# A change to a kernel

A Trainium2 kernel in raw Bass. Each change is traced through the code before it is run; then its result is given, and at the end why.

## The inputs

From the reference program:

~~~python
kernel_name = 'mk_hybrid_d1_jaxref_r8_67dea5'
~~~

The reference program's inputs, by name, type and shape:

~~~text
L0_attn_a_x: float32 [8, 512, 128]
L0_attn_a_Wi: float32 [128, 512]
L0_attn_a_bi: float32 [512]
L0_attn_a_Wx: float32 [256, 384]
L0_attn_a_bx: float32 [384]
L0_attn_a_Wdt: float32 [64, 256]
L0_attn_a_bdt: float32 [256]
L0_attn_a_A_log: float32 [256, 64]
L0_attn_a_Dp: float32 [256]
L0_attn_a_Wo: float32 [256, 128]
L0_attn_a_bo: float32 [128]
L0_attn_a_gamma: float32 [128]
L0_attn_a_beta: float32 [128]
L0_attn_b_Lambda_re: float32 [64]
L0_attn_b_Lambda_im: float32 [64]
L0_attn_b_B: float32 [64, 128, 2]
L0_attn_b_C: float32 [128, 64, 2]
L0_attn_b_D: float32 [128]
L0_attn_b_log_step: float32 [64, 1]
L0_ffn_Wg: float32 [128, 8]
L0_ffn_W1: float32 [8, 128, 256]
L0_ffn_W2: float32 [8, 128, 256]
L0_ffn_W3: float32 [8, 256, 128]
~~~

## The kernel

This version passes the check below. Parts that the changes do not touch are left out, as marked.

~~~python
from contextlib import ExitStack
import concourse.bass as bass
from concourse import mybir
ALU = mybir.AluOpType
ACT = mybir.ActivationFunctionType
F32 = mybir.dt.float32
BF16 = mybir.dt.bfloat16
I32 = mybir.dt.int32
AX_X = mybir.AxisListType.X
NB, L, D = 8, 512, 128
DI, NS = 256, 64
E, HID = 8, 256
TT = L // 128
PAIRS = DI // 2
HALF = PAIRS // 2
QUADS, PER_QUAD = 4, 16
EPS = 1e-5
LOWEST = -1e30
DUOS, DUO_HALF = PAIRS // 2, PAIRS // 4
D_RING, W_RING, H_RING = 2, 3, 4
CHUNKS, PER_CHUNK = 4, 4
SUM_AT = 6
Y_LAG = 4
WEIGH_LAG, SUM_LAG = 3, 6
ACT_LAG, TANH_LAG = 3, 2
PI = 3.141592653589793
MOE_AT = {1: 26, 2: 103}
QUARTER_SLOTS = 11
FIRST_LATE_TILE, FIRST_LATE_OUTPUT = 9, 3
LATE_OUTPUTS = {3: 0, 4: 8, 5: 12, 6: 16, 7: 20}
def tile_at(j):
    return QUARTER_SLOTS * j // 4
def is_late_tile(m, j):
    return m == 2 and j >= FIRST_LATE_TILE
def is_late_output(m, e):
    return m == 2 and e >= FIRST_LATE_OUTPUT
def tile_slot(m, j):
    at = MOE_AT[m] + tile_at(j)
    return max(0, at - PAIRS) if is_late_tile(m, j) else at
def output_slot(m, e):
    return LATE_OUTPUTS[e] if is_late_output(m, e) else MOE_AT[m] + max(tile_at(2 * e + 1) + 1 + Y_LAG, 7 if e == 0 else 0)
S5_AT = output_slot(1, E - 1) + SUM_LAG - 3
GATES_AT, RES_AT = 24, 36
PRE_AT = 68
SETUP_AT = PRE_AT + 10
SETUP_ROWS_AT = PRE_AT + 9
MATRICES_AT = PRE_AT + 40
SCALE_AT = 52
LN_AT = [PRE_AT - 6, 7, 16, S5_AT, MOE_AT[2] - 8]
RSTD_LAG, NORM_LAG = 6, 6
ROUTE = 14
FIRST_LOADS, PROJECTION_LOADS, LATE_LOADS, EXPERT_LOADS = 6, 13, 12, 3
GAP_TILE = 2
KINDS = ("late", "post", "pre")
PE_STEPS = [
    (5, "post", "Y", "z"), (MOE_AT[1] - 2, "post", "Y", "x1T"), (MOE_AT[1], "post", "Y", "lg1"),
    (S5_AT + 6, "post", "Y", "uT"), (S5_AT + 8, "post", "H", "P1"), (S5_AT + 8, "post", "Y", "P2"),
    (S5_AT + 14, "post", "H", "s5"), (S5_AT + 17, "post", "Y", "s5t"),
    (MOE_AT[2] - 2, "post", "Y", "x3T"), (MOE_AT[2], "post", "Y", "lg2"),
] + [(PRE_AT + _n, "pre", _b, _name) for _n, _b, _name in (
    (0, "H", "xnT"), (2, "G", "in0"), (3, "H", "in1"), (6, "G", "in2"), (7, "H", "in3"), (10, "G", "stepsB"),
    (13, "G", "C0"), (14, "H", "C1"), (16, "G", "dt0"), (24, "H", "dt1"))]
for _m in MOE_AT:
    for _j in range(2 * E):
        PE_STEPS.append((tile_slot(_m, _j), "late" if is_late_tile(_m, _j) else "post", "H", f"h{_m}_{_j}"))
        PE_STEPS.append((tile_slot(_m, _j) + 1, "late" if is_late_tile(_m, _j) else "post", "G", f"g{_m}_{_j}"))
    for _e in range(E):
        PE_STEPS.append((output_slot(_m, _e), "late" if is_late_output(_m, _e) else "post", "Y", f"y{_m}_{_e}"))
PE_STEPS.sort(key=lambda s: (s[0], KINDS.index(s[1])))
SLOT = {name: slot for slot, _, _, name in PE_STEPS}
BANK = {name: bank for _, _, bank, name in PE_STEPS}
def tiles_in(m, late):
    return [j for j in range(2 * E) if is_late_tile(m, j) == late]
def outputs_in(m, late):
    return [e for e in range(E) if is_late_output(m, e) == late]
def tile_of(k):
    return k // HALF, (k % HALF) // QUADS, k % QUADS
def before_in_ring(duo, ring):
    return duo - ring if duo >= ring else max(d for d in range(DUOS) if d % ring == duo % ring) - DUOS
def moe_pe(m, late):
    return sorted(([] if late else [(MOE_AT[m], "lg", 0)]) + [(SLOT[f"h{m}_{j}"], "h", j) for j in tiles_in(m, late)]
                  + [(SLOT[f"g{m}_{j}"], "g", j) for j in tiles_in(m, late)]
                  + [(SLOT[f"y{m}_{e}"], "y", e) for e in outputs_in(m, late)], key=lambda s: s[0])
def moe_v(m, late):
    return sorted([(SLOT[f"h{m}_{j}"] + 1, "h", j) for j in tiles_in(m, late)]
                  + [(SLOT[f"g{m}_{j}"] + 1, "g", j) for j in tiles_in(m, late)], key=lambda s: s[0])
def moe_act(m, late):
    return sorted([(SLOT[f"h{m}_{j}"] + TANH_LAG, "h", j) for j in tiles_in(m, late)]
                  + [(SLOT[f"y{m}_{e}"] + WEIGH_LAG + n, "y", 2 * e + n) for e in outputs_in(m, late) for n in range(2)],
                  key=lambda s: s[0])
class Turn:
    def __init__(self, b, pre, post, late, pres, posts, lates):
        self.b, self.on, self.done = b, {"pre": pre, "post": post, "late": late}, {"pre": pres, "post": posts, "late": lates}
        self.pre, self.post, self.late = pre, post, late
    def begin(self, bank):
        kinds = [s[1] for s in PE_STEPS if s[2] == bank]
        return 1 + sum((self.done[kind] * kinds.count(kind) for kind in KINDS[1:]), self.done["late"] * kinds.count("late"))
    def before(self, name):
        bank = BANK[name]
        return self.begin(bank) + [s[3] for s in PE_STEPS if s[2] == bank and self.on[s[1]]].index(name)
def both(one, other):
    left = [[next(g), g] for g in (one, other)]
    while left:
        first = min(left, key=lambda n: n[0])
        yield first[0]
        first[0] = next(first[1], None)
        left = [n for n in left if n[0] is not None]
def known(n, below):
    return isinstance(n, int) and n < below
def weave(pair, tasks):
    todo = [[t, next(t, None)] for t in tasks]
    for slot in range(PAIRS if pair else 0):
        pair(slot)
        for t in todo:
            while t[1] is not None and t[1] <= slot:
                t[1] = next(t[0], None)
    while any(t[1] is not None for t in todo):
        t = min((t for t in todo if t[1] is not None), key=lambda t: t[1])
        t[1] = next(t[0], None)
def hybrid_kernel(nc, x, Wi, bi, Wx, bx, Wdt, bdt, A_log, Dp, Wo, bo, gamma, beta, Lre, Lim, SB, SC, SD, log_step,
                  Wg, W1, W2, W3, c_ident, c_sel, c_wsum, c_rev, u_rows, out):
    d_rows = nc.dram_tensor("d_rows", (NB, DI, L), F32, kind="Internal").ap()
    b_rows = nc.dram_tensor("b_rows", (NB, NS, L), F32, kind="Internal").ap()
    with ExitStack() as ctx:
        def sb(name, shape, dt=F32):
            return ctx.enter_context(nc.sbuf_tensor(name, shape, dt))
        def sem(name):
            return ctx.enter_context(nc.semaphore(name))
        wi = sb("wi", [128, 2 * DI]); wx = sb("wx", [128, 2, 2 * NS + DI])
        wdt = sb("wdt", [NS, DI]); wo = sb("wo", [128, 2, D]); wg = sb("wg", [128, E])
        w1 = sb("w1", [128, E, HID]); w2 = sb("w2", [128, E, HID]); w3 = sb("w3", [128, E, 2, D])
        ident = sb("ident", [128, 128])
        wsum = sb("wsum", [128, 32])
        rev = sb("rev", [128, E])
        hbi = sb("hbi", [128, 4]); bxs = sb("bxs", [128, 1]); bxc = sb("bxc", [128, 2])
        bdts = sb("bdts", [128, 2]); dps_ = sb("dps_", [128, 2]); bcs = sb("bcs", [128, 3, D])
        one_col = sb("one_col", [128, 1]); mhalf = sb("mhalf", [128, TT]); minus = sb("minus", [128, TT]); eps = sb("eps", [128, TT])
        al = sb("al", [128, 2 * QUADS, PER_QUAD]); nega = al
        s5p = sb("s5p", [128, 3]); s5w = sb("s5w", [128, 32]); s5i = sb("s5i", [128, 1], I32)
        mb = sb("mb", [128, 2, 128]); mc = sb("mc", [128, 2, 128])
        cosT = sb("cosT", [128, L]); sinT = sb("sinT", [128, L]); rT = sb("rT", [128, L]); sdt = sb("sdt", [128, 1])
        xnew = sb("xnew", [128, TT, D]); xn = sb("xn", [128, TT, D]); xnT = sb("xnT", [128, L])
        th = sb("th", [128, 2, L]); vh = sb("vh", [128, 2, L]); spa, du, dl = th, th, vh
        xs = sb("xs", [128, 2, L]); sres = sb("sres", [128, 2, L])
        steps_and_b = sb("steps_and_b", [128, L]); cm = sb("cm", [128, 2, L])
        dr = sb("dr", [128, 2, QUADS, L]); ur = sb("ur", [128, 2, QUADS, L]); br = sb("br", [128, PER_QUAD, L])
        cg = sb("cg", [128, 2, L]); xd = sb("xd", [128, 2, L]); resa = sb("resa", [128, TT, D])
        w = sb("w", [128, W_RING, 2, L]); h = sb("h", [128, H_RING, 2, L])
        y3 = sb("y3", [128, 2, L])
        z = sb("z", [128, TT, D]); x1 = sb("x1", [128, TT, D]); x2 = sb("x2", [128, TT, D]); nrm = sb("nrm", [128, TT, D]); nT = sb("nT", [128, L])
        bst = sb("bst", [128, 5, TT, 6]); bag = sb("bag", [128, 5, TT, 2]); var = sb("var", [128, 5, TT]); rs = sb("rs", [128, 5, TT]); nm = sb("nm", [128, 5, TT])
        yk = sb("yk", [128, TT, D]); rt = sb("rt", [128, 6, TT, E]); rc = sb("rc", [128, 4, TT])
        tq = sb("tq", [128, 2, L]); sq = sb("sq", [128, 2, L]); aq = sb("aq", [128, 4, L])
        rows, ones1 = aq[0:1, 0, 0:3 * D].rearrange("a (n c) -> a n c", n=3), aq[0:1, 1, 0:128]
        sbt, sct = z[0:NS, 0:2, :].rearrange("p a c -> p (a c)").rearrange("p (h j) -> p h j", j=2), z[:, 2, :].rearrange("p (n j) -> p n j", j=2)
        bb, cc = nrm[0:NS, :, :], x1[:, 0:2, :].rearrange("p j (c n) -> p j c n", c=2)
        zt = [tq[:, 0, :], tq[:, 1, :], sq[:, 0, :], sq[:, 1, :]]
        yT = zt[2]
        banks = {n: ctx.enter_context(nc.psum_tensor("bank" + n, [128, 512], F32)) for n in "HGY"}
        da = [ctx.enter_context(nc.psum_tensor(f"da{j}", [128, 2, 512], F32)) for j in range(D_RING)]
        ys = ctx.enter_context(nc.psum_tensor("ys", [128, 512], F32))
        filled = {n: sem("filled" + n) for n in "HGY"}
        drained = {n: sem("drained" + n) for n in "HGY"}
        first_loads = sem("first_loads"); loads = sem("loads"); late_loads = sem("late_loads"); expert_loads = sem("expert_loads"); halved = sem("halved"); x_in = sem("x_in"); residual_in = sem("residual_in"); x_out = sem("x_out")
        ones_ready = sem("ones_ready"); angles_ready = sem("angles_ready"); matrices_ready = sem("matrices_ready")
        setup_done = sem("setup_done"); outputs_scaled = sem("outputs_scaled"); setup_chain = sem("setup_chain"); rows_spread = sem("rows_spread")
        matrices_turned = sem("matrices_turned"); setup_a = sem("setup_a"); diagonal_a = sem("diagonal_a")
        steps_stored = [sem("steps_stored0"), sem("steps_stored1")]; inputs_stored = [sem("inputs_stored0"), sem("inputs_stored1")]; b_stored = sem("b_stored")
        delta_in = [sem("delta_in0"), sem("delta_in1")]; input_in = [sem("input_in0"), sem("input_in1")]
        b_in = [sem(f"b_in{c}") for c in range(CHUNKS)]
        decay_ready = sem("decay_ready"); product_ready = sem("product_ready")
        scanned = sem("scanned"); summed = sem("summed"); ys_taken = sem("ys_taken")
        gate_ready = sem("gate_ready"); skip_ready = sem("skip_ready"); direct_ready = sem("direct_ready"); c_ready = sem("c_ready"); res_ready = sem("res_ready")
        stats_ready = [sem(f"stats_ready{k}") for k in range(5)]; moments_ready = [sem(f"moments_ready{k}") for k in range(5)]
        rstd_ready = [sem(f"rstd_ready{k}") for k in range(5)]; normed = [sem(f"normed{k}") for k in range(5)]
        tanh_ready = sem("tanh_ready"); biased_ready = sem("biased_ready"); abs_ready = sem("abs_ready"); relu_ready = sem("relu_ready"); exp_ready = sem("exp_ready"); log_ready = sem("log_ready")
        inputs_ready = sem("inputs_ready")
        sums_gated = sem("sums_gated"); scaled_ready = sem("scaled_ready"); x1_ready = sem("x1_ready"); shifted_ready = sem("shifted_ready")
        gap_ready = sem("gap_ready"); gap_tanh_ready = sem("gap_tanh_ready"); routed = sem("routed")
        hidden_tanh_ready = sem("hidden_tanh_ready"); weighted = sem("weighted"); added = sem("added")
        sin_ready = sem("sin_ready"); turned_ready = sem("turned_ready"); diagonal_scanned = sem("diagonal_scanned"); real_ready = sem("real_ready")
        block = ctx.enter_context(nc.Block())
        def turns(eng, pre_a, scan, post, late, first=()):
            weave(None, [pre_a(Turn(-1, True, False, False, 0, 0, 0))] + list(first))
            scan(Turn(0, True, False, False, 1, 0, 0))
            scan(Turn(1, True, True, False, 2, 0, 0))
            with eng.Fori(2, NB - 1) as b:
                scan(Turn(b, True, True, True, b + 1, b - 1, b - 2))
            scan(Turn(NB - 1, False, True, True, NB, NB - 2, NB - 3))
            t = Turn(NB, False, True, True, NB, NB - 1, NB - 2)
            weave(None, [late(t), post(t)])
            weave(None, [late(Turn(NB + 1, False, False, True, NB, NB, NB - 1))])
        def tasks_of(t, pre_a, post, late):
            return ([late(t)] if t.late else []) + ([post(t)] if t.post else []) + ([pre_a(t)] if t.pre else [])
        @block.sync
        def _(sp):
            def load(signal, dst, src):
                sp.dma_start(dst, src).then_inc(signal, 16)
            load(x_in, xnew[:, :, :], x[0].rearrange("(a p) c -> p a c", p=128))
            load(first_loads, ident[:, :], c_ident)
            load(first_loads, wi[:, :], Wi)
            load(loads, wx[:, :, :], Wx.rearrange("(k p) n -> p k n", p=128))
# ... lines 203 to 215 left out
            def store_b(t):
                i = t.b + 1
                sp.wait_ge(drained[BANK["stepsB"]], t.before("stepsB") + 1)
                sp.nop(nofuse=True)
                sp.dma_start(b_rows[i], steps_and_b[NS:2 * NS, :]).then_inc(b_stored, 16)
            def rows_of(rows_, i, half):
                return rows_[i, 128 * half:128 * half + 128, :]
            def store_steps(t, half):
                i = t.b + 1
                sp.wait_ge(drained[BANK[f"dt{half}"]], t.before(f"dt{half}") + 1)
                sp.nop(nofuse=True)
                sp.dma_start(rows_of(d_rows, i, half).rearrange("(i q) t -> q i t", q=QUADS), dl[:, half, :]).then_inc(steps_stored[half], 16)
            def store_inputs(t, half):
                i = t.b + 1
                sp.wait_ge(inputs_ready, 2 * i + half + 1)
                sp.nop(nofuse=True)
                sp.dma_start(rows_of(u_rows, i, half).rearrange("(i q) t -> q i t", q=QUADS), du[:, half, :]).then_inc(inputs_stored[half], 16)
            def spread_rows(rows_, i, half, dst, landed):
                src = rows_of(rows_, i, half).rearrange("(i q) t -> i (q t)", q=QUADS)
                sp.dma_start(dst[:, half, :, :].rearrange("p q t -> p (q t)"), src.unsqueeze(1).to_broadcast([32, QUADS, QUADS * L])).then_inc(landed[half], 16)
            def load_steps(i, half):
                sp.wait_ge(steps_stored[half], 16 * i + 16)
                sp.nop(nofuse=True)
                if not known(i, 1):
                    sp.wait_ge(decay_ready, PAIRS * (i - 1) + HALF * (half + 1))
                    sp.nop(nofuse=True)
                spread_rows(d_rows, i, half, dr, delta_in)
            def load_inputs(i, half):
                sp.wait_ge(inputs_stored[half], 16 * i + 16)
                sp.nop(nofuse=True)
                if not known(i, 1):
                    sp.wait_ge(product_ready, DUOS * (i - 1) + DUO_HALF * (half + 1))
                    sp.nop(nofuse=True)
                spread_rows(u_rows, i, half, ur, input_in)
            def load_b(i, chunk):
                sp.wait_ge(b_stored, 16 * i + 16)
                sp.nop(nofuse=True)
                if not known(i, 1):
                    sp.wait_ge(product_ready, DUOS * (i - 1) + DUO_HALF + 2 * PER_CHUNK * (chunk + 1))
                    sp.nop(nofuse=True)
                src = b_rows[i].rearrange("(j n) t -> j (n t)", j=QUADS)[:, PER_CHUNK * chunk * L:PER_CHUNK * (chunk + 1) * L]
                sp.dma_start(br[:, PER_CHUNK * chunk:PER_CHUNK * (chunk + 1), :].rearrange("p n t -> p (n t)"),
                             src.unsqueeze(0).to_broadcast([32, QUADS, PER_CHUNK * L])).then_inc(b_in[chunk], 16)
            def pre_a(t):
                i = t.b + 1
                first = known(t.b, 0)
                if not first:
                    yield PRE_AT - 14
                    sp.wait_ge(normed[0], 4 * i)
                    sp.nop(nofuse=True)
                    sp.dma_start(xnew[:, :, :], x[i].rearrange("(a p) c -> p a c", p=128)).then_inc(x_in, 16)
                yield SLOT["stepsB"] + 4
                store_b(t)
                yield HALF + 18
                load_b(i, 0)
                yield SLOT["dt1"] + 10
                store_steps(t, 0)
                store_inputs(t, 0)
                yield SLOT["dt1"] + 12
                load_steps(i, 0)
                load_inputs(i, 0)
                yield SLOT["dt1"] + 14
                store_steps(t, 1)
                store_inputs(t, 1)
# ... lines 280 to 289 left out
            def post(t):
                c = t.b - 1
                yield 0
                if not known(c, 1):
                    sp.wait_ge(moments_ready[4], 4 * c)
                    sp.nop(nofuse=True)
                sp.dma_start(x1[:, :, :], x[c].rearrange("(a p) c -> p a c", p=128)).then_inc(residual_in, 16)
            def late(t):
                c = t.b - 2
                yield SLOT["y2_7"] + 8
                sp.wait_ge(added, 2 * E * (c + 1))
                sp.nop(nofuse=True)
                sp.dma_start(out[c].rearrange("(a p) c -> p a c", p=128), x2[:, :, :]).then_inc(x_out, 16)
            def scan(t):
                def pair(k):
                    if k == 0 and not known(t.b, 1):
                        load_b(t.b, CHUNKS - 1)
                        load_steps(t.b, 1)
                        load_inputs(t.b, 1)
                weave(pair, tasks_of(t, pre_a, post, late))
# ... lines 310 to 312 left out
        def _(pe):
            def claim(t, name):
                pe.wait_ge(drained[BANK[name]], t.before(name))
                return banks[BANK[name]]
            def is_filled(t, name, ins):
                ins.then_inc(filled[BANK[name]], 1)
            def turn_tiles(t, name, src):
                p = claim(t, name)
                for a in range(TT):
                    ins = nc.tensor.transpose(p[:, a * 128:(a + 1) * 128], src(a), ident[:, :])
                is_filled(t, name, ins)
# ... lines 324 to 326 left out
            def setup():
                yield SETUP_ROWS_AT
                pe.wait_ge(loads, 16 * PROJECTION_LOADS)
                pe.wait_ge(ones_ready, 1)
                nc.tensor.matmul(ys[:, 0:3 * D], ones1, rows[:, :, :].rearrange("a n c -> a (n c)"),
                                 start=True, stop=True).then_inc(rows_spread, 1)
            def diagonal_setup():
                yield MATRICES_AT
                pe.wait_ge(late_loads, 16 * LATE_LOADS)
                pe.wait_ge(matrices_ready, 1)
                for j in range(4):
                    nc.tensor.transpose(banks["Y"][:, j * 64:(j + 1) * 64], bb[:, j, :], ident[0:64, 0:64])
                for j in range(2):
                    ins = nc.tensor.transpose(banks["Y"][:, 256 + j * 128:256 + (j + 1) * 128], cc[:, j, :, :].rearrange("h c p -> h (c p)"), ident[:, :])
                ins.then_inc(matrices_turned, 1)
            def pre_a(t):
                i = t.b + 1
                yield SLOT["xnT"]
                pe.wait_ge(normed[0], 4 * i + 4)
                turn_tiles(t, "xnT", lambda a: xn[:, a, :])
                for m in range(4):
                    yield SLOT[f"in{m}"]
                    p = claim(t, f"in{m}")
                    if m == 0:
                        pe.wait_ge(drained[BANK["xnT"]], t.before("xnT") + 1)
                    is_filled(t, f"in{m}", nc.tensor.matmul(p[:, :], wi[:, m * 128:(m + 1) * 128], xnT[:, :],
                                                            start=True, stop=True))
                for name, lhs in (("stepsB", lambda k: wx[:, k, 0:2 * NS]), ("C0", lambda k: wx[:, k, 2 * NS:2 * NS + 128]),
                                  ("C1", lambda k: wx[:, k, 2 * NS + 128:2 * NS + 256])):
                    yield SLOT[name]
                    p = claim(t, name)
                    if name == "stepsB":
                        for m in range(2):
                            pe.wait_ge(drained[BANK[f"in{m}"]], t.before(f"in{m}") + 1)
# ... lines 361 to 363 left out
                for m in range(2):
                    yield SLOT[f"dt{m}"]
                    p = claim(t, f"dt{m}")
                    if m == 0:
                        pe.wait_ge(drained[BANK["stepsB"]], t.before("stepsB") + 1)
                    is_filled(t, f"dt{m}", nc.tensor.matmul(p[:, :], wdt[:, m * 128:(m + 1) * 128], steps_and_b[0:NS, :],
                                                            start=True, stop=True))
# ... lines 371 to 404 left out
            def post(t):
# ... lines 406 to 419 left out
                for k, name in enumerate(("P1", "P2")):
# ... lines 421 to 423 left out
                    is_filled(t, name, nc.tensor.matmul(p[:, :], mb[:, k, :], nT[:, :], start=True, stop=True))
                yield SLOT["s5"]
                p = claim(t, "s5")
                pe.wait_ge(real_ready, c + 1)
                nc.tensor.matmul(p[:, :], mc[:, 0, :], zt[0], start=True, stop=False)
                pe.wait_ge(drained[BANK["P2"]], t.before("P2") + 1)
                is_filled(t, "s5", nc.tensor.matmul(p[:, :], mc[:, 1, :], zt[1], start=False, stop=True))
                yield SLOT["s5t"]
                pe.wait_ge(drained[BANK["s5"]], t.before("s5") + 1)
                turn_tiles(t, "s5t", lambda a: yT[:, a * 128:(a + 1) * 128])
                yield from moe(t, 2, False)
            def late(t):
                yield from moe(t, 2, True)
            def scan(t):
                def sum_states(group):
                    n, half = group % PER_QUAD, group // PER_QUAD
                    pe.wait_ge(scanned, PAIRS * t.b + 4 * group + 4)
                    if n == 0:
                        if known(32 * t.b + group, 1):
                            pe.wait_ge(setup_done, 1)
                        else:
                            pe.wait_ge(ys_taken, 2 * t.b + half)
                    for q in range(QUADS):
                        ins = nc.tensor.matmul(ys[32 * q:32 * q + 32, :], wsum[:, :], h[:, (2 * group + q // 2) % H_RING, q % 2, :],
                                               start=(n == 0), stop=(n == PER_QUAD - 1))
                    ins.then_inc(summed, 1)
                def pair(k):
                    if k % 4 == SUM_AT % 4 and k >= SUM_AT:
                        sum_states((k - SUM_AT) // 4)
                def tail():
                    yield PAIRS
                    for group in range((PAIRS - 1 - SUM_AT) // 4 + 1, PAIRS // 4):
                        sum_states(group)
# ... lines 457 to 459 left out
        def _(act):
            A = nc.scalar.activation
            def got(t, name):
                act.wait_ge(filled[BANK[name]], t.before(name) + 1)
                return banks[BANK[name]]
            def copy_out(t, name, dst, src=None, func=ACT.Copy, **kw):
                p = got(t, name)
                A(dst, p[:, :] if src is None else src(p), func, **kw).then_inc(drained[BANK[name]], 1)
            def load_columns(signal, dst, src, at, n):
                for m in range(n):
                    act.dma_start(dst[:, m:m + 1], src[at + 128 * m:at + 128 * (m + 1)].rearrange("(p a) -> p a", a=1)).then_inc(signal, 16)
# ... lines 471 to 475 left out
            def setup():
                yield SETUP_ROWS_AT
                act.wait_ge(loads, 16 * PROJECTION_LOADS)
                A(al[:, :, :], al[:, :, :], ACT.Exp).then_inc(setup_a, 1)
            def diagonal_setup():
                yield PRE_AT + 1
                act.wait_ge(late_loads, 16 * LATE_LOADS)
                A(s5w[:, 0:1], s5p[:, 2:3], ACT.Exp).then_inc(diagonal_a, 1)
                yield PRE_AT + 4
                act.wait_ge(angles_ready, 1)
                A(s5w[:, 3:4], s5w[:, 2:3], ACT.Exp).then_inc(diagonal_a, 1)
                A(s5w[:, 6:7], s5w[:, 4:5], ACT.Sin).then_inc(diagonal_a, 1)
                A(s5w[:, 7:8], s5w[:, 5:6], ACT.Sin).then_inc(diagonal_a, 1)
            def normalize(k, i, at, src, dst):
                yield at + NORM_LAG
                act.wait_ge(rstd_ready[k], 4 * i + 4)
                for a in range(TT):
                    A(dst[:, a, :], src[:, a, :], ACT.Identity, bias=nm[:, k, a:a + 1], scale=rs[:, k, a:a + 1]).then_inc(normed[k], 1)
            def pre_a(t):
                i = t.b + 1
                yield from normalize(0, i, LN_AT[0], xnew, xn)
                yield SLOT["xnT"] + ACT_LAG
                copy_out(t, "xnT", xnT[:, :])
                if known(i, 1):
                    act.wait_ge(halved, 1)
                for m in range(4):
# ... lines 502 to 509 left out
                    A(p[:, :], p[:, :], ACT.Identity, bias=hbi[:, m:m + 1], scale=0.5).then_inc(biased_ready, 1)
                yield SLOT["stepsB"] + ACT_LAG
                if not known(i, 1):
                    act.wait_ge(b_stored, 16 * i)
                copy_out(t, "stepsB", steps_and_b[:, :], None, ACT.Identity, bias=bxs[:, 0:1])
                for m in range(2):
                    yield SLOT[f"C{m}"] + ACT_LAG
# ... lines 517 to 519 left out
                for m in range(2):
# ... lines 521 to 524 left out
                    A(p[:, :], p[:, :], ACT.Relu, bias=bdts[:, m:m + 1]).then_inc(relu_ready, 1)
                yield SLOT["dt1"] + ACT_LAG + 1
                act.wait_ge(abs_ready, 2 * i + 2)
                A(spa[:, :, :], spa[:, :, :], ACT.Exp, scale=-1.0).then_inc(exp_ready, 1)
                yield SLOT["dt1"] + ACT_LAG + 2
                act.wait_ge(exp_ready, i + 1)
                A(spa[:, :, :], spa[:, :, :], ACT.Ln, bias=one_col[:, 0:1]).then_inc(log_ready, 1)
# ... lines 532 to 563 left out
            def post(t):
                c = t.b - 1
                yield from normalize(1, c, LN_AT[1], z, nrm)
                yield from normalize(2, c, LN_AT[2], x1, nrm)
                yield from moe(t, 1, False)
                yield from normalize(3, c, LN_AT[3], x1, nrm)
                yield SLOT["uT"] + ACT_LAG
                copy_out(t, "uT", nT[:, :])
                yield from normalize(4, c, LN_AT[4], x2, nrm)
                yield from moe(t, 2, False)
            def late(t):
                yield from moe(t, 2, True)
            def skips(t):
                b = t.b
                for half in range(2):
                    yield GATES_AT + 3 * half
                    if half == 0 and not known(b, 1):
                        act.wait_ge(ys_taken, 2 * b)
                    A(xd[:, half, :], xs[:, half, :], ACT.Copy, scale=dps_[:, half:half + 1]).then_inc(skip_ready, 1)
            def scan(t):
                def pair(k):
                    half, n, q = tile_of(k)
                    duo = k // 2
                    if k == 0 and known(t.b, 1):
                        act.wait_ge(setup_done, 1)
                    if k % HALF == 0:
                        act.wait_ge(delta_in[half], 16 * t.b + 16)
                    if not known(PAIRS * t.b + k, 2 * D_RING):
                        act.wait_ge(scanned, PAIRS * t.b + k - 2 * D_RING + 1)
                    A(da[duo % D_RING][:, k % 2, 1:L], dr[:, half, q, 1:L], ACT.Exp,
                      scale=nega[:, QUADS * half + q, n:n + 1]).then_inc(decay_ready, 1)
# ... lines 595 to 597 left out
        def _(pool):
            G = nc.gpsimd
            def rstd(k, i, at):
                yield at
                pool.wait_ge(moments_ready[k], 4 * i + 4)
                G.tensor_tensor(var[:, k, :], bag[:, k, :, 1], eps[:, :], ALU.add).then_inc(rstd_ready[k], 1)
                pool.wait_ge(rstd_ready[k], 4 * i + 1)
                G.tensor_tensor(rs[:, k, :], var[:, k, :], mhalf[:, :], ALU.pow).then_inc(rstd_ready[k], 1)
                pool.wait_ge(rstd_ready[k], 4 * i + 2)
                G.tensor_tensor(nm[:, k, :], bag[:, k, :, 0], rs[:, k, :], ALU.mult).then_inc(rstd_ready[k], 1)
                pool.wait_ge(rstd_ready[k], 4 * i + 3)
                G.tensor_tensor(nm[:, k, :], nm[:, k, :], minus[:, :], ALU.mult).then_inc(rstd_ready[k], 1)
            def scale_outputs():
                for n in range(QUADS):
                    yield SCALE_AT + 3 * n
                    if n == 0:
                        pool.wait_ge(expert_loads, 16 * EXPERT_LOADS)
                    part = w3[:, 2 * n:2 * n + 2, :, :].rearrange("p e k c -> p (e k c)")
                    G.tensor_scalar(part, part, 0.25, None, ALU.mult).then_inc(outputs_scaled, 1)
            def pre_a(t):
                i = t.b + 1
                yield from rstd(0, i, LN_AT[0] + RSTD_LAG)
                for half in range(2):
                    yield SLOT["dt1"] + 12 + half
                    if half == 0:
                        for m in range(4):
                            pool.wait_ge(drained[BANK[f"in{m}"]], t.before(f"in{m}") + 1)
                    pool.wait_ge(drained[BANK[f"dt{half}"]], t.before(f"dt{half}") + 1)
                    G.tensor_tensor(du[:, half, :], dl[:, half, :], xs[:, half, :], ALU.mult).then_inc(inputs_ready, 1)
            def expert_sums(t, m, is_late):
                c = t.b - 2 if is_late else t.b - 1
                total = (x1, x2)[m - 1]
                for e in outputs_in(m, is_late):
                    yield SLOT[f"y{m}_{e}"] + SUM_LAG
                    pool.wait_ge(weighted, 3 * (E * (2 * c + m - 1) + e + 1))
                    pool.wait_ge(drained["Y"], t.before(f"y{m}_{e}") + 1)
                    if e > 0:
                        pool.wait_ge(added, E * (2 * c + m - 1) + e)
                    G.tensor_tensor(total[:, :, :], total[:, :, :], yk[:, :, :], ALU.add).then_inc(added, 1)
# ... lines 637 to 652 left out
            def late(t):
                yield from expert_sums(t, 2, True)
            def gates(t):
                b = t.b
                for half in range(2):
                    yield GATES_AT + 3 + 3 * half
                    if half == 0:
                        if not known(b, 1):
                            pool.wait_ge(ys_taken, 2 * b)
                        pool.wait_ge(c_ready, b + 1)
                    G.tensor_tensor(cg[:, half, :], cm[:, half, :], sres[:, half, :], ALU.mult).then_inc(gate_ready, 1)
                    yield GATES_AT + 4 + 3 * half
                    pool.wait_ge(skip_ready, 2 * b + half + 1)
                    G.tensor_tensor(xd[:, half, :], xd[:, half, :], sres[:, half, :], ALU.mult).then_inc(direct_ready, 1)
                yield RES_AT
                if t.post:
                    pool.wait_ge(x1_ready, b)
# ... lines 670 to 678 left out
                        pool.wait_ge(setup_done, 1)
                    if k % HALF == 0:
                        pool.wait_ge(input_in[half], 16 * t.b + 16)
                    if half == 0 and k % (QUADS * PER_CHUNK) == 0:
                        pool.wait_ge(b_in[n // PER_CHUNK], 16 * t.b + 16)
                    freed = before_in_ring(duo, W_RING)
                    if not known(DUOS * t.b + freed, 0):
                        pool.wait_ge(scanned, PAIRS * t.b + 2 * freed + 2)
                    G.tensor_tensor(w[:, duo % W_RING, :, :], ur[:, half, q:q + 2, :],
                                            br[:, n:n + 1, :].to_broadcast([128, 2, L]), ALU.mult).then_inc(product_ready, 1)
                weave(pair, [gates(t)] + ([scale_outputs()] if known(t.b, 1) else []) + tasks_of(t, pre_a, post, late))
            turns(pool, pre_a, scan, post, late)
        @block.vector
        def _(v):
            V = nc.vector
            step = [0]
            def got(t, name):
                v.wait_ge(filled[BANK[name]], t.before(name) + 1)
                return banks[BANK[name]]
            def drain(name, ins):
                ins.then_inc(drained[BANK[name]], 1)
            def chain(ins):
                step[0] += 1
                ins.then_inc(setup_chain, 1)
                v.wait_ge(setup_chain, step[0])
            chain(V.memset(one_col[:, :], 1.0))
            chain(V.memset(mhalf[:, :], -0.5))
            chain(V.memset(minus[:, :], -1.0))
            chain(V.memset(eps[:, :], EPS))
            chain(V.memset(ones1, 1.0))
            v.sem_inc(ones_ready, 1)
            for n in "HG":
                v.sem_inc(drained[n], 1)
            v.wait_ge(first_loads, 16 * FIRST_LOADS)
            chain(V.tensor_scalar(hbi[:, :], hbi[:, :], 0.5, None, ALU.mult))
            v.sem_inc(halved, 1)
            def setup():
                yield SETUP_ROWS_AT + 1
                for j in range(D_RING):
                    chain(V.memset(da[j][:, :, 0:1], 0.0))
                chain(V.tensor_reduce(wsum[:, :], ident[:, :].rearrange("p (i j) -> p i j", j=QUADS), AX_X, ALU.add))
                v.wait_ge(setup_a, 1)
                chain(V.tensor_scalar(nega[:, :, :], al[:, :, :], -1.0, None, ALU.mult))
                v.wait_ge(rows_spread, 1)
                chain(V.tensor_copy(bcs[:, :, :].rearrange("p n c -> p (n c)"), ys[:, 0:3 * D]))
                v.sem_inc(setup_done, 1)
            def diagonal_setup():
                S = lambda n: s5w[:, n:n + 1]
                yield PRE_AT + 2
                v.wait_ge(late_loads, 16 * LATE_LOADS)
                v.wait_ge(diagonal_a, 1)
                chain(V.tensor_scalar(S(1), s5p[:, 0:1], -1e-4, None, ALU.min))
                chain(V.tensor_tensor(S(2), S(1), S(0), ALU.mult))
                chain(V.tensor_tensor(S(8), s5p[:, 1:2], S(0), ALU.mult))
                yield PRE_AT + 3
                chain(V.tensor_scalar(S(9), S(8), 1.0 / (2 * PI), None, ALU.mult))
                chain(V.tensor_copy(s5i[:, :], S(9)))
                chain(V.tensor_copy(S(10), s5i[:, :]))
                chain(V.scalar_tensor_tensor(S(8), S(10), -6.28125, S(8), ALU.mult, ALU.add))
                chain(V.scalar_tensor_tensor(S(8), S(10), -(2 * PI - 6.28125), S(8), ALU.mult, ALU.add))
                chain(V.tensor_scalar(S(4), S(8), 0.5, None, ALU.mult))
                chain(V.tensor_scalar(S(5), S(4), -1.0, None, ALU.mult))
                chain(V.tensor_tensor(S(5), S(4), S(5), ALU.max))
                chain(V.tensor_scalar(S(5), S(5), -1.0, PI / 2, ALU.mult, ALU.add))
                v.sem_inc(angles_ready, 1)
                yield SETUP_AT + 0
                v.wait_ge(diagonal_a, 4)
                c_, s_, er = S(11), S(12), S(3)
                chain(V.tensor_tensor(S(13), S(6), S(6), ALU.mult))
                chain(V.tensor_scalar(S(13), S(13), 2.0, None, ALU.mult))
                chain(V.tensor_scalar(c_, S(13), -1.0, 1.0, ALU.mult, ALU.add))
                chain(V.tensor_tensor(s_, S(6), S(7), ALU.mult))
                chain(V.tensor_scalar(s_, s_, 2.0, None, ALU.mult))
                yield SETUP_AT + 2
                chain(V.tensor_scalar(S(14), er, -1.0, None, ALU.add))
                chain(V.tensor_tensor(S(15), er, S(13), ALU.mult))
                chain(V.tensor_tensor(S(14), S(14), S(15), ALU.subtract))
                chain(V.tensor_tensor(S(15), er, s_, ALU.mult))
                chain(V.tensor_tensor(S(16), S(1), S(1), ALU.mult))
                chain(V.scalar_tensor_tensor(S(16), s5p[:, 1:2], s5p[:, 1:2], S(16), ALU.mult, ALU.add))
                yield SETUP_AT + 3
                chain(V.reciprocal(S(16), S(16)))
                chain(V.tensor_tensor(S(17), S(15), s5p[:, 1:2], ALU.mult))
                chain(V.scalar_tensor_tensor(S(17), S(14), S(1), S(17), ALU.mult, ALU.add))
                chain(V.tensor_tensor(S(17), S(17), S(16), ALU.mult))
                chain(V.tensor_tensor(S(18), S(14), s5p[:, 1:2], ALU.mult))
                chain(V.scalar_tensor_tensor(S(18), S(15), S(1), S(18), ALU.mult, ALU.subtract))
                chain(V.tensor_tensor(S(18), S(18), S(16), ALU.mult))
                yield SETUP_AT + 5
                fr, fi = s5w[0:NS, 17:18], s5w[0:NS, 18:19]
                chain(V.tensor_scalar(bb[:, 3, :], sbt[:, :, 1], fi, None, ALU.mult))
                chain(V.scalar_tensor_tensor(bb[:, 0, :], sbt[:, :, 0], fr, bb[:, 3, :], ALU.mult, ALU.subtract))
                chain(V.tensor_scalar(bb[:, 3, :], sbt[:, :, 0], fi, None, ALU.mult))
                chain(V.scalar_tensor_tensor(bb[:, 1, :], sbt[:, :, 1], fr, bb[:, 3, :], ALU.mult, ALU.add))
                yield SETUP_AT + 7
                chain(V.tensor_copy(bb[:, 2, :], bb[:, 1, :]))
                chain(V.tensor_scalar(bb[:, 3, :], bb[:, 0, :], -1.0, None, ALU.mult))
                yield SETUP_AT + 9
                chain(V.tensor_copy(cc[:, 0, 0, :], sct[:, :, 0]))
                chain(V.tensor_scalar(cc[:, 0, 1, :], sct[:, :, 1], -1.0, None, ALU.mult))
                chain(V.tensor_copy(cc[:, 1, 0, :], cc[:, 0, 1, :]))
                chain(V.tensor_scalar(cc[:, 1, 1, :], sct[:, :, 0], -1.0, None, ALU.mult))
                v.sem_inc(matrices_ready, 1)
                yield SETUP_AT + 11
                chain(V.memset(cosT[:, 0:1], 1.0))
                chain(V.memset(sinT[:, 0:1], 0.0))
                n = 1
                while n < L:
                    yield SETUP_AT + 10 + n.bit_length()
                    chain(V.tensor_scalar(rT[:, 0:n], sinT[:, 0:n], s_, None, ALU.mult))
                    chain(V.scalar_tensor_tensor(cosT[:, n:2 * n], cosT[:, 0:n], c_, rT[:, 0:n], ALU.mult, ALU.subtract))
                    chain(V.tensor_scalar(rT[:, 0:n], cosT[:, 0:n], s_, None, ALU.mult))
                    chain(V.scalar_tensor_tensor(sinT[:, n:2 * n], sinT[:, 0:n], c_, rT[:, 0:n], ALU.mult, ALU.add))
                    yield SETUP_AT + 10 + n.bit_length()
                    chain(V.tensor_tensor(S(19), s_, s_, ALU.mult))
                    chain(V.tensor_tensor(S(20), c_, s_, ALU.mult))
                    chain(V.tensor_tensor(S(21), c_, c_, ALU.mult))
                    chain(V.tensor_tensor(c_, S(21), S(19), ALU.subtract))
                    chain(V.tensor_scalar(s_, S(20), 2.0, None, ALU.mult))
                    n *= 2
                chain(V.tensor_scalar(rT[:, :], cosT[:, :], 0.0, er, ALU.mult, ALU.add))
                yield MATRICES_AT + 2
                v.wait_ge(matrices_turned, 1)
                chain(V.tensor_copy(mb[:, :, :].rearrange("p n c -> p (n c)"), banks["Y"][:, 0:256]))
                chain(V.tensor_copy(mc[:, :, :].rearrange("p n c -> p (n c)"), banks["Y"][:, 256:512]))
                v.sem_inc(drained["Y"], 1)
            def moments(k, i, at, src):
                yield at
                for a in range(TT):
                    ins = V.bn_stats(bst[:, k, a, :], src[:, a, :]).then_inc(stats_ready[k], 1)
                v.wait_ge(stats_ready[k], 4 * i + 4)
                v.nop(nofuse=True)
                for a in range(TT):
                    ins = V.bn_aggr(bag[:, k, a, :], bst[:, k, a, :]).then_inc(moments_ready[k], 1)
            def pre_a(t):
                i = t.b + 1
                yield LN_AT[0]
                v.wait_ge(x_in, 16 * i + 16)
                yield from moments(0, i, LN_AT[0], xnew)
                for m in range(4):
                    yield SLOT[f"in{m}"] + 2
                    if m == 0 and not known(i, 1):
                        v.wait_ge(gate_ready, 2 * i)
                        v.wait_ge(direct_ready, 2 * i)
                    v.wait_ge(tanh_ready, 4 * i + m + 1)
                    v.wait_ge(biased_ready, 4 * i + m + 1)
                    dst = xs[:, m, :] if m < 2 else sres[:, m - 2, :]
                    drain(f"in{m}", V.scalar_tensor_tensor(dst, th[:, m % 2, :], 1.0, banks[BANK[f"in{m}"]][:, :], ALU.add, ALU.mult))
                for m in range(2):
                    yield SLOT["dt1"] + 6 + m
                    v.wait_ge(relu_ready, 2 * i + m + 1)
                    v.wait_ge(log_ready, i + 1)
                    drain(f"dt{m}", V.tensor_tensor(dl[:, m, :], spa[:, m, :], banks[BANK[f"dt{m}"]][:, :], ALU.add))
                for m in range(2):
                    v.wait_ge(drained[BANK[f"C{m}"]], t.before(f"C{m}") + 1)
                v.sem_inc(c_ready, 1)
            def take_sums(b, half, t, at):
                yield at
                v.wait_ge(summed, PAIRS // 4 * b + HALF // 4 * (half + 1))
                v.wait_ge(gate_ready, 2 * b + half + 1)
                v.wait_ge(direct_ready, 2 * b + half + 1)
                if half == 0 and t.post:
                    v.wait_ge(filled[BANK["z"]], t.before("z") + 1)
                V.tensor_tensor(ys[:, :], ys[:, :], cg[:, half, :], ALU.mult).then_inc(sums_gated, 1)
                yield at + 1
                v.wait_ge(sums_gated, 2 * b + half + 1)
                V.tensor_tensor(y3[:, half, :], ys[:, :], xd[:, half, :], ALU.add).then_inc(ys_taken, 1)
            def routing(t, m):
                c = t.b - 1
                yield SLOT[f"lg{m}"] + 1
                p = got(t, f"lg{m}")
                done = [0]
                r0 = ROUTE * (2 * c + m - 1)
                def link(ins):
                    done[0] += 1
                    ins.then_inc(routed, 1)
                    v.wait_ge(routed, r0 + done[0])
                def R(n):
                    if n in (1, 3, 5):
                        return rt[:, n, :, :]
                    return p[:, TT * E * (n + 1):TT * E * (n + 2)].rearrange("p (a e) -> p a e", e=E)
                largest = [rc[:, 0, :], p[:, 256:256 + TT], rc[:, 1, :]]
                spread = lambda ap: ap.unsqueeze(2).to_broadcast([128, TT, E])
                revb = rev[:, :].unsqueeze(1).to_broadcast([128, TT, E])
                logits = p[:, 0:TT * E].rearrange("p (a e) -> p a e", e=E)
                src = logits
                for n in range(2):
                    link(V.tensor_reduce(largest[n], src, AX_X, ALU.max))
                    link(V.tensor_tensor(R(0), src, spread(largest[n]), ALU.is_equal))
                    link(V.tensor_tensor(R(0), R(0), revb, ALU.mult))
                    yield SLOT[f"lg{m}"] + 1 + 2 * n
                    link(V.tensor_reduce(largest[2], R(0), AX_X, ALU.max))
                    link(V.tensor_tensor(R(1 + n), R(0), spread(largest[2]), ALU.is_equal))
                    if n == 0:
                        link(V.scalar_tensor_tensor(R(3), R(1), LOWEST, logits, ALU.mult, ALU.add))
                        src = R(3)
                        yield SLOT[f"lg{m}"] + 2
                V.tensor_tensor(rc[:, 3, :], largest[1], largest[0], ALU.subtract).then_inc(gap_ready, 1)
                link(V.tensor_tensor(R(4), R(2), R(1), ALU.subtract))
                link(V.tensor_tensor(R(5), R(2), R(1), ALU.add))
                yield SLOT[f"lg{m}"] + 5
                v.wait_ge(gap_tanh_ready, 2 * c + m)
                link(V.tensor_tensor(R(4), R(4), spread(rc[:, 2, :]), ALU.mult))
                drain(f"lg{m}", V.tensor_tensor(rt[:, 0, :, :], R(4), R(5), ALU.add))
                v.wait_ge(drained[BANK[f"lg{m}"]], t.before(f"lg{m}") + 1)
                assert done[0] == ROUTE, done[0]
            def moe_tiles(t, m, is_late):
                c = t.b - 2 if is_late else t.b - 1
                for slot, name, n in moe_v(m, is_late):
                    yield slot
                    if name == "h":
                        p = got(t, f"h{m}_{n}")
                        v.wait_ge(hidden_tanh_ready, 4 * E * c + 2 * E * (m - 1) + n + 1)
                        drain(f"h{m}_{n}", V.scalar_tensor_tensor(sq[:, n % 2, :], tq[:, n % 2, :], 1.0, p[:, :],
                                                                  ALU.add, ALU.mult))
                    elif name == "g":
                        p = got(t, f"g{m}_{n}")
                        v.wait_ge(drained[BANK[f"h{m}_{n}"]], t.before(f"h{m}_{n}") + 1)
                        if is_late and not is_late_output(m, n // 2 - 2):
                            v.wait_ge(filled["Y"], t.begin("Y"))
                        elif n >= 4:
                            v.wait_ge(filled["Y"], t.before(f"y{m}_{n // 2 - 2}") + 1)
                        drain(f"g{m}_{n}", V.tensor_tensor(aq[:, n % 4, :], sq[:, n % 2, :], p[:, :], ALU.mult))
            def post(t):
                c = t.b - 1
                yield from take_sums(c, 1, t, 1)
                yield SLOT["z"] + 2
                p = got(t, "z")
                v.wait_ge(res_ready, c + 1)
                drain("z", V.tensor_tensor(z[:, :, :].rearrange("p a c -> p (a c)"), p[:, :],
                                           resa[:, :, :].rearrange("p a c -> p (a c)"), ALU.add))
                v.wait_ge(drained[BANK["z"]], t.before("z") + 1)
                yield from moments(1, c, LN_AT[1], z)
                yield LN_AT[2]
                v.wait_ge(x1_ready, c + 1)
                yield from moments(2, c, LN_AT[2], x1)
                yield from both(moe_tiles(t, 1, False), routing(t, 1))
                flat = lambda ap: ap[:, :, :].rearrange("p a c -> p (a c)")
                yield LN_AT[3]
                v.wait_ge(added, E * (2 * c + 1))
                yield from moments(3, c, LN_AT[3], x1)
                yield SLOT["P1"] + 1
                p1, p2 = got(t, "P1"), got(t, "P2")
                drain("P1", V.tensor_tensor(zt[2], p1[:, :], cosT[:, :], ALU.mult))
                V.tensor_tensor(p2[:, :], p2[:, :], sinT[:, :], ALU.mult).then_inc(sin_ready, 1)
                yield SLOT["P1"] + 2
                v.wait_ge(drained[BANK["P1"]], t.before("P1") + 1)
                v.wait_ge(sin_ready, c + 1)
                V.tensor_tensor(p2[:, :], zt[2], p2[:, :], ALU.add).then_inc(turned_ready, 1)
                yield SLOT["P1"] + 3
                v.wait_ge(turned_ready, c + 1)
                V.tensor_tensor_scan(p2[:, :], rT[:, :], p2[:, :], 0.0, ALU.mult, ALU.add).then_inc(diagonal_scanned, 1)
                yield SLOT["P1"] + 4
                v.wait_ge(diagonal_scanned, c + 1)
                V.tensor_tensor(zt[0], p2[:, :], cosT[:, :], ALU.mult).then_inc(real_ready, 1)
                yield SLOT["P1"] + 5
                drain("P2", V.tensor_tensor(zt[1], p2[:, :], sinT[:, :], ALU.mult))
                yield SLOT["s5"] + 1
                p = got(t, "s5")
                drain("s5", V.scalar_tensor_tensor(yT[:, :], nT[:, :], sdt[:, 0:1], p[:, :], ALU.mult, ALU.add))
                yield SLOT["s5t"] + 1
                p = got(t, "s5t")
                if not known(c, 1):
                    v.wait_ge(x_out, 16 * c)
                drain("s5t", V.tensor_tensor(flat(x2), flat(x1), p[:, :], ALU.add))
                v.wait_ge(drained[BANK["s5t"]], t.before("s5t") + 1)
                yield from moments(4, c, LN_AT[4], x2)
                yield from both(moe_tiles(t, 2, False), routing(t, 2))
            def late(t):
                yield from moe_tiles(t, 2, True)
            def scan(t):
                def pair(k):
                    duo = k // 2
                    v.wait_ge(decay_ready, PAIRS * t.b + k + 1)
                    if k % 2 == 0:
                        v.wait_ge(product_ready, DUOS * t.b + duo + 1)
                        if not known(DUOS * t.b + duo, H_RING):
                            v.wait_ge(summed, DUO_HALF * t.b + (duo - H_RING) // 2 + 1)
                    V.tensor_tensor_scan(h[:, duo % H_RING, k % 2, :], da[duo % D_RING][:, k % 2, :], w[:, duo % W_RING, k % 2, :],
                                         0.0, ALU.mult, ALU.add).then_inc(scanned, 1)
                weave(pair, [take_sums(t.b, 0, t, HALF + SUM_AT - 1)]
                      + tasks_of(t, pre_a, post, late))
            turns(v, pre_a, scan, post, late, [setup(), diagonal_setup()])
_INS = ['L0_attn_a_x', 'L0_attn_a_Wi', 'L0_attn_a_bi', 'L0_attn_a_Wx', 'L0_attn_a_bx', 'L0_attn_a_Wdt', 'L0_attn_a_bdt',
# ... lines 963 to 965 left out
def kernel(**inputs):
# ... lines 967 to 979 left out
    for name, a in [(n, inputs[n]) for n in _INS] + list(constants.items()):
        a = _np.ascontiguousarray(a)
        arrays[f"in_{name}_dram"] = a
        args.append(nc.dram_tensor(f"in_{name}_dram", a.shape, _mybir.dt.from_np(a.dtype), kind="ExternalInput").ap())
    args.append(nc.dram_tensor("u_rows", (8, 256, 512), _mybir.dt.float32, kind="Internal").ap())
    args.append(nc.dram_tensor("out_0_dram", (8, 512, 128), _mybir.dt.float32, kind="ExternalOutput").ap())
# ... lines 986 to 989 left out
~~~

## The check

Each version is built for the chip and then run in the instruction-level simulator with its race detector on. The run must end, and the outputs must be finite and agree with the reference within bounds. A version can fail by a data race, a semaphore race, a deadlock, NaN or inf, wrong values, a read of memory that it has not written, or a refusal by the build. The simulator fills memory that was never written with NaN and refuses most reads of bytes that still belong to an earlier tile.

## Change 1, to the kernel above

~~~diff
--- before.py
+++ after.py
@@ -24,10 +24,10 @@
 WEIGH_LAG, SUM_LAG = 3, 6
 ACT_LAG, TANH_LAG = 3, 2
 PI = 3.141592653589793
-MOE_AT = {1: 26, 2: 103}
+MOE_AT = {1: 28, 2: 105}
 QUARTER_SLOTS = 11
-FIRST_LATE_TILE, FIRST_LATE_OUTPUT = 9, 3
-LATE_OUTPUTS = {3: 0, 4: 8, 5: 12, 6: 16, 7: 20}
+FIRST_LATE_TILE, FIRST_LATE_OUTPUT = 8, 3
+LATE_OUTPUTS = {3: 0, 4: 7, 5: 12, 6: 18, 7: 23}
 def tile_at(j):
     return QUARTER_SLOTS * j // 4
 def is_late_tile(m, j):
@@ -40,7 +40,7 @@
 def output_slot(m, e):
     return LATE_OUTPUTS[e] if is_late_output(m, e) else MOE_AT[m] + max(tile_at(2 * e + 1) + 1 + Y_LAG, 7 if e == 0 else 0)
 S5_AT = output_slot(1, E - 1) + SUM_LAG - 3
-GATES_AT, RES_AT = 24, 36
+GATES_AT, RES_AT = 44, 54
 PRE_AT = 68
 SETUP_AT = PRE_AT + 10
 SETUP_ROWS_AT = PRE_AT + 9
@@ -55,11 +55,11 @@
 PE_STEPS = [
     (5, "post", "Y", "z"), (MOE_AT[1] - 2, "post", "Y", "x1T"), (MOE_AT[1], "post", "Y", "lg1"),
     (S5_AT + 6, "post", "Y", "uT"), (S5_AT + 8, "post", "H", "P1"), (S5_AT + 8, "post", "Y", "P2"),
-    (S5_AT + 14, "post", "H", "s5"), (S5_AT + 17, "post", "Y", "s5t"),
+    (S5_AT + 15, "post", "H", "s5"), (S5_AT + 18, "post", "Y", "s5t"),
     (MOE_AT[2] - 2, "post", "Y", "x3T"), (MOE_AT[2], "post", "Y", "lg2"),
 ] + [(PRE_AT + _n, "pre", _b, _name) for _n, _b, _name in (
-    (0, "H", "xnT"), (2, "G", "in0"), (3, "H", "in1"), (6, "G", "in2"), (7, "H", "in3"), (10, "G", "stepsB"),
-    (13, "G", "C0"), (14, "H", "C1"), (16, "G", "dt0"), (24, "H", "dt1"))]
+    (0, "H", "xnT"), (2, "G", "in0"), (3, "H", "in1"), (7, "G", "in2"), (8, "H", "in3"), (11, "G", "stepsB"),
+    (13, "G", "C0"), (15, "H", "C1"), (16, "G", "dt0"), (26, "H", "dt1"))]
 for _m in MOE_AT:
     for _j in range(2 * E):
         PE_STEPS.append((tile_slot(_m, _j), "late" if is_late_tile(_m, _j) else "post", "H", f"h{_m}_{_j}"))
@@ -816,7 +816,7 @@
                 v.wait_ge(x_in, 16 * i + 16)
                 yield from moments(0, i, LN_AT[0], xnew)
                 for m in range(4):
-                    yield SLOT[f"in{m}"] + 2
+                    yield SLOT[f"in{m}"] + 3
                     if m == 0 and not known(i, 1):
                         v.wait_ge(gate_ready, 2 * i)
                         v.wait_ge(direct_ready, 2 * i)
~~~

### Trace

1. The diff, hunk by hunk.
 - `MOE_AT` goes 26/103 to 28/105. It moves every `h`, `g`, `lg`, `x1T`, `x3T` slot and every `y` slot but the late outputs', and `S5_AT` and `LN_AT[3:5]` through them (banks H, G, Y).
 - `FIRST_LATE_TILE` goes 9 to 8, and `LATE_OUTPUTS` changes. These touch the `aq`, `sq`, `tq` rings and banks H, G, Y.
 - `GATES_AT, RES_AT` go to 44, 54. These touch `cg`, `xd`, `resa`, `gate_ready`, `direct_ready`, `skip_ready`.
 - `s5` and `s5t` move one slot later relative to `S5_AT` (banks H, Y).
 - The pre steps move: `in2` +7, `in3` +8, `stepsB` +11, `C1` +15, `dt1` +26 (banks G, H).
 - The Vector drain of `in{m}` moves to `SLOT + 3`. It writes `xs`, `sres` and reads `th`.

2. Slots. `tile_at(j) = 11*j//4` gives 0, 2, 5, 8, 11, 13, 16, 19, 22, 24, 27, 30, 33, 35, 38, 41. For m=1, `h1_0` is at 28, `h1_14` at 66, `h1_15` at 69 and `g1_15` at 70. Before the change `h1_15` was at 67 and `g1_15` at 68. `output_slot(1,7)` = 28+41+5 = 74, so `S5_AT` = 77; `uT` 83, `P1`/`P2` 85, `s5` 92, `s5t` 95, `x3T` 103, `lg2` 105. `PRE_AT` stays 68, so `xnT` 68, `in0` 70, `in1` 71, `in2` 75, `in3` 76, `stepsB` 79, `C0` 81, `C1` 83, `dt0` 84, `dt1` 94.

3. Late tiles. For m=2, j=8 has 105+22 = 127, and `max(0, 127-128)` = 0. j=9 is at 1, 10 at 4, 11 at 7, 15 at 18. Does tile 8 overwrite `aq[:, 0]` before `y2_2` has read tile 4? It takes the branch `if is_late and not is_late_output(m, n // 2 - 2)`, since 8//2-2 = 2 is below 3. It then waits `filled["Y"]` at `t.begin("Y")`, which counts all Y fills of the earlier turns, `y2_2` included. That closes it. Tile 10 waits for `y2_3`. The late outputs at 7, 12, 18, 23 follow their last `g` tiles (slots 2, 8, 13, 19).

4. Bank Y order in a full turn: `y2_3` 0, `z` 5, `y2_4` 7, `y2_5` 12, `y2_6` 18, `y2_7` 23, `x1T` 26, `lg1` 28. The relative order is that of the old slots 0, 5, 8, 12, 16, 20, 24, 26.

5. Bank H order around the pre steps. `PE_STEPS.sort` uses (slot, kind), so the new order is `h1_14` (66), `xnT` (68), `h1_15` (69), `in1` (71), `in3` (76), `C1` (83), `P1` (85), `s5` (92), `dt1` (94). Under the old slots `h1_15` (67) came before `xnT` (68). The change swaps these two. The handshake is one bank: `claim` does `pe.wait_ge(drained[BANK[name]], t.before(name))`, and `before` is `begin` plus the index in that sorted list. So `h1_15` may be written only when every earlier H step, `xnT` last among them, has been drained. Does each engine's program order allow that?

6. Who drains `xnT`: ScalarE. `pre_a` there does `yield SLOT["xnT"] + ACT_LAG`, that is 68+3 = 71, then `copy_out(t, "xnT", xnT[:, :])`, which increments `drained["H"]`. Who first consumes `h1_15`: `moe_act` puts it at `SLOT[f"h{m}_{j}"] + TANH_LAG`, 69+2 = 71. Both fall in ScalarE slot 71.

7. Which comes first within slot 71? `weave` goes through `todo` in list order, advancing each task while its slot is at or below the current one. `tasks_of` returns late, then post, then pre. The expert tanh belongs to `post`, and the `xnT` copy to `pre_a`. So ScalarE issues the tanh of `h1_15` before the copy of `xnT`. The Trainium skill's PSUM page states that ScalarE's queue is strict FIFO, so a waiting tanh holds the copy behind it.

8. Follow it with turn 1, the first with both pre and post (`Turn(1, True, True, False, 2, 0, 0)`).
 - TensorE slot 68: `xnT` is transposed into H once `normed[0]` reaches 4*2+4 = 12. ScalarE normalises at `LN_AT[0] + NORM_LAG` = 62+6 = 68, so this is met, and `filled["H"]` rises.
 - TensorE slot 69: `h1_15` waits `drained["H"]` at `before("h1_15")`, one above `before("xnT")`. Only the drain of `xnT` supplies that last count.
 - ScalarE slot 71, post: the tanh of `h1_15` needs the fill of `h1_15`, which TensorE has not issued.
 - ScalarE slot 71, pre: the `xnT` copy that would free H is queued after that tanh.
 Vector's drain of `h1_15` at slot 70 waits for the same tile, and for `hidden_tanh_ready`. The cycle is ScalarE tanh → TensorE `h1_15` → ScalarE `xnT` copy → ScalarE tanh.

9. Could an extra H drain break it? `drained["H"]` gains one per H step plus the initial `v.sem_inc(drained[n], 1)`. Later H steps (`in1`, `C1`) are behind `h1_15` in TensorE's program. `drained["H"]` can therefore not reach the count from elsewhere. Turn 0 has no post and does not meet it.

10. Left-out lines: the bodies of ScalarE's `moe` and its `weave` call are not printed. The tanh must follow a fill of its bank, since `hidden_tanh_ready` gates Vector's use of `tq` made from that bank. `moe_act` and `tasks_of` are printed.

11. Old placement, as a check: the `h1_15` tanh fell at 67+2 = 69 and the `xnT` copy at 71, with `h1_15` ahead of `xnT` in H. No cycle arises there, so the two-slot move of `MOE_AT[1]` is what creates it.

12. The other moves. `in2` at 75 claims G after `in0` is drained by Vector at 73, and `in3` at 76 follows `in1` at 74. `stepsB` at 79 follows `in2` at 78, and `C1` at 83 follows `in3` at 79. `dt1` at 94 follows `s5`, drained at 93. GpSimd issues its gates at 47 to 51, before `take_sums` at 69 waits on `gate_ready`. The residual at 54 waits `x1_ready`, which belongs to early post. No further fault shows.

13. Weighing: the ring and late-tile moves are covered by their waits. The H-bank swap gives a circular wait in turn 1 on every schedule, because a strict in-order queue holds the tanh ahead of the drain that its own input needs. The forecast is a deadlock. The remaining doubt is the unprinted ScalarE body.

Verdict before the run: it deadlocks (chance of passing: 5 in 100).

### Result

The version deadlocked.

~~~text
DeadlockException: Deadlock detected!
simulate(): machine quiescent with 9 timeline(s) still parked — deadlock:
  Core 0: ACT waits for PE, PE waits for ACT.
  The program has branches, so an instruction said to be still to come may never run.
  Core 0: ACT is stuck at I-3536 (EventSemaphore, just before kernel.py:547): filledH (Sem100) is 27 and must be >= 28. PE I-915 (Matmult, kernel.py:390) would add 1, but PE is stuck at it; 129 more instructions would add to it.
  Core 0: PE is stuck at I-915 (Matmult, kernel.py:390): drainedH (Sem103) is 26 and must be >= 27. ACT I-3543 (Activation, kernel.py:467) would add 1, but comes 5 instructions after I-3536, where ACT is stuck; 130 more instructions would add to it.
  Core 0: PL is stuck at I-5912 (EventSemaphore, just before kernel.py:636): weighted (Sem182) is 18 and must be >= 21. ACT I-3540 (Activation, kernel.py:559) would add 1, but comes 3 instructions after I-3536, where ACT is stuck; 173 more instructions would add to it.
  Core 0: SP is stuck at I-178 (EventSemaphore, just before kernel.py:220): drainedG (Sem104) is 26 and must be >= 30. ACT I-3596 (Activation, kernel.py:467) would add 1, but comes 37 instructions after I-3536, where ACT is stuck; 122 more instructions would add to it.
  Core 0: DVE is stuck at I-8100 (EventSemaphore, just before kernel.py:892): filledH (Sem100) is 27 and must be >= 28. PE I-915 (Matmult, kernel.py:390) would add 1, but PE is stuck at it; 129 more instructions would add to it.
~~~

## Trying a fix

Steps 5 to 8 found this. ACT at I-3536 needs `filledH` 28, the fill of `h1_15`; PE I-915, its claim, needs `drainedH` 27, the drain of `xnT`; ACT I-3543 is that copy, five instructions behind. Issuing the copy in ScalarE slot 70 suffices.

~~~diff
--- before.py
+++ after.py
@@ -495,5 +495,5 @@
                 i = t.b + 1
                 yield from normalize(0, i, LN_AT[0], xnew, xn)
-                yield SLOT["xnT"] + ACT_LAG
+                yield SLOT["xnT"] + ACT_LAG - 1
                 copy_out(t, "xnT", xnT[:, :])
                 if known(i, 1):
~~~

The copy falls in ScalarE slot 70, ahead of the tanh of `h1_15` in 71, and its own input needs only `normed[0]`, supplied in slot 68. H then drains and `h1_15` follows. No count or buffer changes. The orders of `in0` behind `g1_15`, `P1` behind `C1`, and `x1T` behind `y2_7` were followed without finding a cycle. The risk is a fault of another moved slot, in left-out lines, hidden until now. Chance of passing: 84 in 100.

The patched version passed the check.

The run confirms that taking the `xnT` copy one slot earlier clears the cycle and that no second fault stopped this check; the patched version was not run on a chip. It cures the fault and keeps every line of change 1, adding no wait. It gives up one slot of slack before that copy. The forecast's "needs only `normed[0]`" is false: `claim(t, "xnT")` also waits for `drained["H"]`, the drain of `h1_14`.

## Why change 1 failed

The deciding rule joins the code's per-bank turn order to the Trainium skill's strict FIFO for ScalarE: where one in-order engine issues both, a drain that lets a later tile be filled must come ahead of that engine's wait for that tile's fill. Before the change the bank order protected these lines, since `h1_15` had its turn ahead of `xnT`. A chip would hang too, since the wait cycle is in the queues themselves (not run).

The trace in hindsight. Steps 5 to 8 decided it, and they hold. Step 10 left a doubt over the unprinted ScalarE `moe` and `weave` call; the result settles the part that matters, since the wait for the tile's fill does precede the copy. The trace named no second fault, and none showed. Step 12's moves all stay in the patched version, which passed with them together; none of them was tested alone.

To carry over. When a slot table also fixes the turn order of a shared PSUM bank, recompute that order after moving one group, then check that each in-order engine issues its drains and waits in the same order, ties within a slot included.
